# A change to a kernel

A Trainium2 kernel in Tile for eight cores. Each change is traced through the code before it is run; then its result is given, and at the end why.

## The inputs

From the reference program:

~~~python
kernel_name = 'mk_prb_d1_jaxref_r4_b65854'
~~~

The reference program's inputs, by name, type and shape, before any split over the cores:

~~~text
L0_attn_x: bfloat16 [2, 2048, 512]
L0_attn_in_proj_w: bfloat16 [2048, 512]
L0_attn_conv_w: bfloat16 [1024, 4]
L0_attn_conv_b: bfloat16 [1024]
L0_attn_x_proj_w: bfloat16 [1296, 1024]
L0_attn_dt_proj_w: bfloat16 [16, 16]
L0_attn_dt_proj_b: bfloat16 [16]
L0_attn_A_log: bfloat16 [16]
L0_attn_D: bfloat16 [16]
L0_attn_out_proj_w: bfloat16 [512, 1024]
L0_ffn_w1: bfloat16 [1408, 512]
L0_ffn_w2: bfloat16 [1408, 512]
L0_ffn_w3: bfloat16 [512, 1408]
~~~

## The kernel

This version passes the check below.

~~~python
import numpy as np
import ml_dtypes
from concourse import mybir
import concourse.bass as bass
BF = mybir.dt.bfloat16
F32 = mybir.dt.float32
AF = mybir.ActivationFunctionType
OP = mybir.AluOpType
PS = bass.MemoryType.PSUM
AX = mybir.AxisListType
def input_shard_spec():
    eight = (("core_a", "core_b", "hbm"), None)
    return {
        "L0_attn_in_proj_w": eight,
        "L0_ffn_w1": eight,
        "L0_ffn_w2": eight,
        "L0_ffn_w3": eight,
        "L0_attn_out_proj_w": eight,
    }
def _consts():
    bf = ml_dtypes.bfloat16
    k = np.arange(128)
    tri = (k[:, None] <= k[None, :]).astype(np.float32)
    cbf = np.concatenate([np.eye(128, dtype=np.float32), tri], axis=1).astype(bf)
    col = np.arange(2048) // 128
    r = np.arange(64)
    ind = np.where(((r % 32)[:, None] == col[None, :]) & (r % 32 < 16)[:, None], -1.0, 0.0).astype(bf)
    lsel = np.zeros((8, 512), np.float32)
    for e in range(2):
        for c in range(4):
            lsel[e * 4 + c, c * 128:(c + 1) * 128] = 1.0
    pc = np.zeros((8, 8), np.float32)
    for rank in range(8):
        q = rank % 4
        pc[rank, 0] = 1.0 if q > 0 else 0.0
        for j in range(3):
            pc[rank, 1 + j] = 0.0 if j < q else -30000.0
        pc[rank, 4] = 1.0 if q > 1 else 0.0
        pc[rank, 5] = 1.0 if q > 2 else 0.0
    return tri, cbf, ind, lsel.astype(bf), pc
def kernel(tc, ins, outs):
    nc = tc.nc
    out = outs[0].rearrange("b s d -> (b s) d")
    x = ins["L0_attn_x"].rearrange("b s d -> (b s) d")
    win, wxp = ins["L0_attn_in_proj_w"], ins["L0_attn_x_proj_w"]
    tri_d, cbf_d, ind_d, lsel_d, pc_d = (nc.inline_tensor(a, name=n) for a, n in zip(
        _consts(), ("k_tri", "k_cbf", "k_ind", "k_lsel", "k_pc")))
    stg = nc.dram_tensor("stg", [8, 128, 1056], BF)
    cst_d = nc.dram_tensor("cst_d", [2, 16, 512], BF)
    V, A, G, T, S = nc.vector, nc.scalar, nc.gpsimd, nc.tensor, nc.sync
    def heads(ap, n=8):
        return ap.rearrange("p (h q) -> p h q", h=n)
    def over(ap, n=8):
        return ap.unsqueeze(2).to_broadcast([128, n, 64])
    with (
        tc.tile_pool(name="P", bufs=1) as P,
        tc.tile_pool(name="W", bufs=2) as W,
        tc.tile_pool(name="mm", bufs=5, space=PS) as MM,
        tc.tile_pool(name="sm", bufs=3, space=PS) as SM,
    ):
        e_win = [P.tile([128, 8, 512], BF, name=f"e_win{i}", tag=f"t_win{i}") for i in range(2)]
        e_wx = P.tile([128, 8, 1024], BF, name="e_wx", tag="t_wx")
        e_wbc = P.tile([128, 8, 256], BF, name="e_wbc", tag="t_m3")
        e_w12 = P.tile([128, 8, 1408], BF, name="e_w12")
        e_w3o = P.tile([128, 8, 1216], BF, name="e_w3o")
        e_gam = P.tile([128, 8, 4], F32, name="e_gam")
        outg = nc.dram_tensor("outg", [4, 8, 128, 512], BF)
        shared = [e_win[0][:], e_win[1][:], e_wx[:], e_wbc[:], e_w12[:], e_w3o[:], e_gam[:], stg[:], outg[:]]
        with (
            tc.collective(replica_groups=[list(range(8))], shared_outs=shared, sems=12) as cc,
            tc.manual_schedule(engines={mybir.EngineType.PE, mybir.EngineType.Activation, mybir.EngineType.DVE,
                                        mybir.EngineType.Pool}),
        ):
            sems = list(cc.sems)
            def bcast(dst, src, acq=None, pat="R p f -> S p R f"):
                s = sems.pop(0)
                inc = cc.remote_dma_broadcast_einops(dst, src, remote_sem=s, repeat=pat)
                cc.wait_inc(s, inc, acquire=[dst if acq is None else acq])
            A.preload_act_table_set("natural_log_exp_and_others")
            pid = S.partition_id()
            natw = P.tile([128, 2, 512], BF, name="natw", tag="t_xd0")
            cbf = P.tile([128, 256], BF, name="cbf")
            ident, trib = cbf[:, 0:128], cbf[:, 128:256]
            A.dma_start(out=cbf[:], in_=cbf_d[:, :])
            A.dma_start(out=natw[:], in_=win.rearrange("(i p) d -> p i d", p=128))
            nat12 = P.tile([88, 4, 512], BF, name="nat12", tag="t_m0")
            nat3 = P.tile([64, 1408], BF, name="nat3")
            nato = P.tile([64, 1024], BF, name="nato")
            xt = P.tile([128, 5, 512], BF, name="xt")
            V.memset(xt[:, 4, :], 0.0)
            xr = x[bass.ds(pid * 512, 512), :].rearrange("(t p) d -> p t d", p=128)
            S.dma_start(out=xt[:, 0:2, :], in_=xr[:, 0:2])
            S.dma_start(out=xt[:, 2:4, :], in_=xr[:, 2:4])
            S.dma_start(out=xt[0:3, 4, :], in_=x[bass.ds((pid * 512 + 4093) % 4096, 3), :])
            pcb = P.tile([128, 8], F32, name="pcb")
            S.dma_start(out=pcb[:], in_=pc_d[bass.ds(pid, 1), :].to_broadcast([128, 8]))
            cwb = P.tile([128, 8, 4], BF, name="cwb")
            cbb = P.tile([128, 8], BF, name="cbb")
            S.dma_start(out=nat12[:, 0:2, :], in_=ins["L0_ffn_w1"].rearrange("(b p) d -> p b d", p=88))
            S.dma_start(out=nat12[:, 2:4, :], in_=ins["L0_ffn_w2"].rearrange("(b p) d -> p b d", p=88))
            with nc.allow_non_contiguous_dma(reason="small weights"):
                S.dma_start(out=cwb[:], in_=ins["L0_attn_conv_w"].rearrange("(m p) k -> p m k", p=128))
                S.dma_start(out=cbb[:], in_=ins["L0_attn_conv_b"][:].rearrange("(m p) -> p m", p=128))
            S.dma_start(out=nat3[:], in_=ins["L0_ffn_w3"][:, :])
            natx = P.tile([128, 1024], BF, name="natx", tag="t_f0")
            natbc = P.tile([32, 1024], BF, name="natbc", tag="t_f2")
            S.dma_start(out=natbc[:], in_=wxp[bass.ds(pid * 32 + 1040, 32), :])
            S.dma_start(out=natx[:], in_=wxp[bass.ds(pid * 128, 128), :])
            wdt = P.tile([16, 1024], BF, name="wdt")
            dtwT = P.tile([16, 16], BF, name="dtwT")
            rows = P.tile([128, 48], BF, name="rows")
            with nc.allow_non_contiguous_dma(reason="small weights"):
                S.dma_start(out=wdt[:], in_=wxp[1024:1040, :])
                S.dma_start(out=dtwT[:], in_=ins["L0_attn_dt_proj_w"].rearrange("h r -> r h"))
            for i, nm in enumerate(("L0_attn_dt_proj_b", "L0_attn_A_log", "L0_attn_D")):
                S.dma_start(out=rows[:, i * 16:(i + 1) * 16], in_=ins[nm][:].partition_broadcast(128))
            S.dma_start(out=nato[:], in_=ins["L0_attn_out_proj_w"][:, :])
            tri = P.tile([128, 128], F32, name="tri")
            S.dma_start(out=tri[:], in_=tri_d[:, :])
            ones = P.tile([128, 128], F32, name="ones")
            V.memset(ones[:], 1.0)
            rx = P.tile([72, 2048], BF, name="rx")
            S.dma_start(out=rx[0:64, :], in_=ind_d[:, :])
            lx = P.tile([72, 512], BF, name="lx")
            V.memset(lx[:], 0.0)
            S.dma_start(out=lx[64:72, :], in_=lsel_d[:, :])
            gs = P.tile([128, 4], F32, name="gs")
            V.memset(gs[:], 0.0)
            junk = P.tile([88, 1408], BF, name="junk", tag="t_xd2")
            for i in range(2):
                pt = SM.tile([128, 512], BF, name="pt", tag="s")
                for kt in range(4):
                    T.transpose(pt[:, kt * 128:(kt + 1) * 128], natw[:, i, kt * 128:(kt + 1) * 128], ident)
                mw = P.tile([128, 512], BF, name=f"mw{i}")
                A.copy(mw[:], pt[:])
                bcast(e_win[i][:], mw[:])
            st = P.tile([128, 5, 6], F32, name="st")
            mv = P.tile([128, 5, 2], F32, name="mv")
            rstd = P.tile([128, 5], F32, name="rstd")
            xn = P.tile([128, 5, 512], BF, name="xn", tag="t_m2")
            xT = P.tile([128, 4, 512], BF, name="xT")
            xTh = P.tile([128, 4, 4], BF, name="xTh")
            def ln(lo, hi):
                for t in range(lo, hi):
                    V.bn_stats(out=st[:, t, :], in_=xt[:, t, :])
                for t in range(lo, hi):
                    V.bn_aggr(out=mv[:, t, :], in_=st[:, t, :])
                V.tensor_scalar(rstd[:, lo:hi], mv[:, lo:hi, 1], 1e-5, None, OP.add)
                A.activation(rstd[:, lo:hi], rstd[:, lo:hi], AF.Ln)
                A.activation(rstd[:, lo:hi], rstd[:, lo:hi], AF.Exp, scale=-0.5)
            def xnorm(t):
                V.tensor_scalar(xn[:, t, :], xt[:, t, :], mv[:, t, 0:1], rstd[:, t:t + 1], OP.subtract, OP.mult)
            def xtrans(hf):
                pt = SM.tile([128, 4, 256], BF, name="pt", tag="s")
                for t in range(2):
                    for kt in range(4):
                        T.transpose(pt[:, kt, t * 128:(t + 1) * 128],
                                    xn[:, hf * 2 + t, kt * 128:(kt + 1) * 128], ident)
                return pt
            def gpart(i):
                if i < 2:
                    A.activation(junk[:, 0:1024].rearrange("p (a b) -> p a b", a=2), nat12[:, 2 * i:2 * i + 2, :],
                                 AF.Abs, accum_out=gs[0:88, i:i + 1])
                else:
                    A.activation(junk[0:64, :], nat3[:], AF.Abs, accum_out=gs[0:64, 2:3])
            ln(0, 4)
            xnorm(0)
            xnorm(1)
            p0 = xtrans(0)
            xnorm(2)
            xnorm(3)
            V.tensor_copy(xT[:, :, 0:256], p0[:])
            p1 = xtrans(1)
            A.copy(xT[:, :, 256:512], p1[:])
            V.bn_stats(out=st[:, 4, :], in_=xt[:, 4, :])
            V.bn_aggr(out=mv[:, 4, :], in_=st[:, 4, :])
            V.tensor_scalar(rstd[:, 4:5], mv[:, 4:5, 1], 1e-5, None, OP.add)
            A.activation(rstd[:, 4:5], rstd[:, 4:5], AF.Ln)
            A.activation(rstd[:, 4:5], rstd[:, 4:5], AF.Exp, scale=-0.5)
            gpart(0)
            gpart(1)
            V.tensor_scalar(rstd[:, 4:5], rstd[:, 4:5], pcb[:, 0:1], None, OP.mult)
            xnorm(4)
            pt = SM.tile([128, 4, 4], BF, name="pt", tag="s")
            for kt in range(4):
                T.transpose(pt[:, kt, :], xn[0:4, 4, kt * 128:(kt + 1) * 128], ident[0:4, 0:4])
            V.tensor_copy(xTh[:], pt[:])
            cw = P.tile([128, 8, 4], F32, name="cw")
            cb = P.tile([128, 8], F32, name="cb")
            rowf = P.tile([128, 48], F32, name="rowf")
            V.tensor_copy(cw[:], cwb[:])
            V.tensor_copy(cb[:], cbb[:])
            def wi(z, m, kt):
                return e_win[m % 2][:, z * 4 + m // 2, kt * 128:(kt + 1) * 128]
            xb = P.tile([128, 8, 520], BF, name="xb", tag="t_m1")
            xbr = P.tile([128, 8, 512], BF, name="xbr", tag="t_xbr")
            sz = P.tile([128, 8, 512], BF, name="sz")
            dtW = P.tile([128, 8, 16], BF, name="dtW")
            mwx = P.tile([128, 8, 128], BF, name="mwx", tag="t_f1")
            mwbc = P.tile([128, 32, 8], BF, name="mwbc")
            conv = []
            def halo(par):
                ph = SM.tile([128, 4, 4], F32, name="ph", tag="s")
                for i in range(4):
                    for kt in range(4):
                        T.matmul(ph[:, i, :], lhsT=wi(0, 2 * i + par, kt), rhs=xTh[:, kt, :], start=kt == 0, stop=kt == 3)
                V.tensor_copy(xb[:, par:8:2, 1:4], ph[:, :, 0:3])
            def in_x(m):
                pm = MM.tile([128, 512], F32, name="pm", tag="m")
                for kt in range(4):
                    T.matmul(pm[:], lhsT=wi(0, m, kt), rhs=xT[:, kt, :], start=kt == 0, stop=kt == 3)
                A.copy(xb[:, m, 4:516], pm[:])
                t3 = W.tile([128, 512], BF, name="t3", tag="b1k", bufs=8)
                A.activation(t3[:], pm[:], AF.Identity, scale=cw[:, m, 3:4], bias=cb[:, m:m + 1])
                tk = []
                for k in range(3):
                    t_ = W.tile([128, 512], BF, name=f"t{k}", tag="b1k", bufs=8)
                    V.tensor_scalar(t_[:], xb[:, m, 1 + k:513 + k], cw[:, m, k:k + 1], None, OP.mult)
                    tk.append(t_)
                V.tensor_tensor(tk[0][:], tk[0][:], tk[1][:], OP.add)
                V.tensor_tensor(tk[2][:], tk[2][:], t3[:], OP.add)
                V.tensor_tensor(tk[0][:], tk[0][:], tk[2][:], OP.add)
                conv.append((m, tk[0]))
            def silu_x():
                m, t_ = conv.pop(0)
                A.activation(xbr[:, m, :], t_[:], AF.Silu)
            def in_z(m):
                pm = MM.tile([128, 512], F32, name="pm", tag="m")
                for kt in range(4):
                    T.matmul(pm[:], lhsT=wi(1, m, kt), rhs=xT[:, kt, :], start=kt == 0, stop=kt == 3)
                A.activation(sz[:, m, :], pm[:], AF.Silu)
            halo(0)
            A.preload_act_table_set("silu_and_others")
            in_x(0)
            in_x(2)
            gpart(2)
            bcast(e_gam[:], gs[:])
            silu_x()
            in_x(4)
            silu_x()
            in_x(6)
            silu_x()
            pt = SM.tile([128, 8, 32], BF, name="pt", tag="s")
            for kt in range(8):
                T.transpose(pt[:, kt, :], natbc[:, kt * 128:(kt + 1) * 128], ident[0:32, 0:32])
            A.copy(mwbc[:].rearrange("p i k -> p k i"), pt[:])
            bcast(e_wbc[:], mwbc[:].rearrange("p a b -> p (a b)"))
            halo(1)
            in_x(1)
            silu_x()
            pt = SM.tile([128, 8, 128], BF, name="pt", tag="s")
            for kt in range(8):
                T.transpose(pt[:, kt, :], natx[:, kt * 128:(kt + 1) * 128], ident)
            A.copy(mwx[:], pt[:])
            bcast(e_wx[:], mwx[:].rearrange("p a b -> p (a b)"))
            in_x(3)
            silu_x()
            in_x(5)
            silu_x()
            in_x(7)
            silu_x()
            V.tensor_copy(rowf[:], rows[:])
            in_z(0)
            silu_x()
            in_z(2)
            pw = SM.tile([128, 8, 16], F32, name="pw", tag="s")
            for kt in range(8):
                T.matmul(pw[:, kt, :], lhsT=wdt[:, kt * 128:(kt + 1) * 128], rhs=dtwT[:], start=True, stop=True)
            V.tensor_copy(dtW[:], pw[:])
            gsum = P.tile([128, 4], F32, name="gsum")
            thr = P.tile([128, 4], F32, name="thr")
            nthr = P.tile([128, 4], F32, name="nthr")
            V.tensor_reduce(gsum[:], e_gam[:].rearrange("p r k -> p k r"), AX.X, OP.add)
            pg = SM.tile([128, 4], F32, name="pg", tag="s")
            T.matmul(pg[:], lhsT=ones[:], rhs=gsum[:], start=True, stop=True)
            V.tensor_scalar(thr[:], pg[:], 1.0 / 720896.0, 1e-8, OP.mult, OP.add)
            V.tensor_scalar(nthr[:], thr[:], -0.5, None, OP.mult)
            V.tensor_scalar(thr[:], thr[:], 0.5, None, OP.mult)
            in_z(4)
            in_z(6)
            in_z(1)
            in_z(3)
            qt = P.tile([88, 3456], BF, name="qt", tag="t_win1")
            q12 = qt[:, 0:2048].rearrange("p (a b) -> p a b", a=4)
            q3 = qt[0:64, 2048:3456]
            Drow = P.tile([128, 1024], BF, name="Drow")
            for i in range(2):
                q_, w_ = q12[:, 2 * i:2 * i + 2, :], nat12[:, 2 * i:2 * i + 2, :]
                V.tensor_scalar(q_, w_, thr[0:88, i:i + 1], None, OP.is_gt)
                V.scalar_tensor_tensor(q_, w_, nthr[0:88, i:i + 1], q_, OP.is_lt, OP.subtract)
            G.tensor_scalar(q3, nat3[:], thr[0:64, 2:3], None, OP.is_gt)
            G.tensor_copy(heads(Drow[:], 16), over(rowf[:, 32:48], 16))
            in_z(5)
            in_z(7)
            def quant12():
                mw12 = P.tile([128, 16, 4, 2, 11], BF, name="mw12", tag="t_m3")
                for hf in range(2):
                    pt = SM.tile([128, 2, 352], BF, name="pt", tag="s")
                    for k in range(2):
                        kt = hf * 2 + k
                        for a in range(4):
                            T.transpose(pt[:, k, a * 88:(a + 1) * 88], q12[:, a, kt * 128:(kt + 1) * 128],
                                        ident[0:88, 0:88])
                        V.tensor_scalar(mw12[:, :, kt].rearrange("p i w j -> p w i j"),
                                        pt[:, k, :].rearrange("p (w i j) -> p w i j", w=2, i=16), -1.0, None, OP.mult)
                bcast(e_w12[:], mw12[:].rearrange("p a b c d -> p (a b c d)"))
            def quant3():
                V.scalar_tensor_tensor(q3, nat3[:], nthr[0:64, 2:3], q3, OP.is_lt, OP.subtract)
                mw3o = P.tile([128, 19, 64], BF, name="mw3o", tag="t_m1")
                q3v = q3.rearrange("p (h j) -> p j h", j=11)
                pt = SM.tile([128, 8, 64], BF, name="pt", tag="s")
                for j in range(8):
                    T.transpose(pt[:, j, :], nato[:, j * 128:(j + 1) * 128], ident[0:64, 0:64])
                A.copy(mw3o[:, 11:19, :], pt[:])
                pt = SM.tile([128, 11, 64], BF, name="pt", tag="s")
                for j in range(11):
                    T.transpose(pt[:, j, :], q3v[:, j], ident[0:64, 0:64])
                V.tensor_scalar(mw3o[:, 0:11, :], pt[:], -0.5, None, OP.mult)
                bcast(e_w3o[:], mw3o[:].rearrange("p a b -> p (a b)"))
            wxv = e_wx[:].rearrange("p r (k c) -> p r k c", k=8)
            wbcv = e_wbc[:].rearrange("p r (i k) -> p (r i) k", k=8)
            kord = (0, 2, 4, 6, 1, 3, 5, 7)
            pd = SM.tile([128, 4, 16], F32, name="pd", tag="s")
            for t in range(4):
                for kt in kord:
                    T.matmul(pd[:, t, :], lhsT=xbr[:, kt, t * 128:(t + 1) * 128], rhs=dtW[:, kt, :],
                             start=kt == 0, stop=kt == 7)
            v = P.tile([128, 4, 16], F32, name="v")
            V.tensor_tensor(v[:], pd[:], rowf[:, 0:16].unsqueeze(1).to_broadcast([128, 4, 16]), OP.add)
            av = P.tile([128, 4, 16], F32, name="av")
            nA = P.tile([128, 16], F32, name="nA")
            A.preload_act_table_set("natural_log_exp_and_others")
            A.activation(nA[:], rowf[:, 16:32], AF.Exp)
            A.activation(av[:], v[:], AF.Abs)
            A.activation(av[:], av[:], AF.Exp, scale=-1.0)
            A.activation(av[:], av[:], AF.Ln, bias=1.0)
            dt = P.tile([128, 4, 16], F32, name="dt")
            V.scalar_tensor_tensor(dt[:], v[:], 0.0, av[:], OP.max, OP.add)
            a_ = P.tile([128, 4, 16], F32, name="a_")
            V.scalar_tensor_tensor(a_[:], dt[:], -1.0, nA[:].unsqueeze(1).to_broadcast([128, 4, 16]), OP.mult, OP.mult)
            bc = []
            for i in range(2):
                pm = MM.tile([128, 512], F32, name="pm", tag="m")
                for kt in kord:
                    T.matmul(pm[:], lhsT=wbcv[:, i * 128:(i + 1) * 128, kt], rhs=xbr[:, kt, :],
                             start=kt == 0, stop=kt == 7)
                t_ = P.tile([128, 512], BF, name=f"bc{i}")
                A.copy(t_[:], pm[:])
                bc.append(t_)
            BT, CT = bc
            Xdt, Xw, DX, F, M = [], [], [], [None], []
            def x_proj(t):
                xd = P.tile([128, 1024], BF, name=f"xd{t}", tag=f"t_xd{t}")
                xw = P.tile([128, 1024], BF, name=f"xw{t}", tag=f"t_xw{t}")
                dx = P.tile([128, 1024], BF, name=f"dx{t}")
                for g in range(2):
                    gs_ = slice(g * 512, (g + 1) * 512)
                    pm = MM.tile([128, 512], F32, name="pm", tag="m")
                    for kt in range(8):
                        T.matmul(pm[:], lhsT=xbr[:, kt, t * 128:(t + 1) * 128], rhs=wxv[:, 4 * g:4 * g + 4, kt, :],
                                 start=kt == 0, stop=kt == 7)
                    xp = W.tile([128, 512], BF, name="xp", tag="b1k", bufs=8)
                    A.copy(xp[:], pm[:])
                    hs = slice(t * 16 + 8 * g, t * 16 + 8 * g + 8)
                    V.tensor_tensor(heads(xw[:, gs_]), heads(pm[:]), over(wdt_[:, hs]), OP.mult)
                    V.tensor_tensor(heads(xd[:, gs_]), heads(pm[:]), over(dt[:, t, 8 * g:8 * g + 8]), OP.mult)
                    G.tensor_tensor(dx[:, gs_], xp[:], Drow[:, gs_], OP.mult)
                Xdt.append(xd)
                Xw.append(xw)
                DX.append(dx)
            def state(c):
                dst = msg[:, 0:1024] if c == 3 else P.tile([128, 1024], BF, name=f"F{c + 1}", tag=f"t_f{c}")[:]
                for g in range(2):
                    gs_ = slice(g * 512, (g + 1) * 512)
                    pm = MM.tile([128, 512], F32, name="pm", tag="m")
                    T.matmul(pm[:], lhsT=Btok[:, c, :], rhs=Xw[c][:, gs_], start=True, stop=True)
                    if c == 0:
                        A.copy(dst[:, gs_], pm[:])
                    else:
                        tmp = W.tile([128, 512], F32, name="ftmp", tag="f2k", bufs=6)
                        G.tensor_tensor(heads(tmp[:]), heads(F[c][:, gs_]), over(dch[:, c, 8 * g:8 * g + 8]), OP.mult)
                        V.tensor_tensor(dst[:, gs_], tmp[:], pm[:], OP.add)
                F.append(dst)
            def scores(i):
                c, g = divmod(i, 4)
                if g == 0:
                    M.append(P.tile([128, 2048], BF, name=f"M{c}", tag=f"t_m{(0, 2, 3, 1)[c]}"))
                gs_ = slice(g * 512, (g + 1) * 512)
                pm = MM.tile([128, 512], F32, name="pm", tag="m")
                T.matmul(pm[:], lhsT=lx[:, c * 128:(c + 1) * 128], rhs=rx[:, gs_], start=True, stop=True)
                r_ = W.tile([128, 512], F32, name="r_", tag="f2k", bufs=6)
                A.activation(r_[:], pm[:], AF.Relu, scale=-1.0)
                l_ = W.tile([128, 512], BF, name="l_", tag="b1k", bufs=8)
                A.activation(l_[:], r_[:], AF.Exp, scale=-1.0)
                V.tensor_tensor(heads(M[c][:, gs_], 4), heads(l_[:], 4),
                                Gm[:, c, :].unsqueeze(1).to_broadcast([128, 4, 128]), OP.mult)
            hid = P.tile([128, 11, 512], BF, name="hid", tag="t_wx")
            w12v = e_w12[:].rearrange("p r (i k w j) -> p (r i) k w j", k=4, w=2, j=11)
            def ffn(j):
                p1 = MM.tile([128, 512], F32, name="pm", tag="m")
                p2 = MM.tile([128, 512], F32, name="pm", tag="m")
                for w_, p_ in ((0, p1), (1, p2)):
                    for kt in range(4):
                        T.matmul(p_[:], lhsT=w12v[:, :, kt, w_, j], rhs=xT[:, kt, :], start=kt == 0, stop=kt == 3)
                th = W.tile([128, 512], BF, name="th", tag="b1k", bufs=8)
                A.activation(th[:], p1[:], AF.Tanh, scale=0.5)
                V.scalar_tensor_tensor(hid[:, j, :], th[:], 1.0, p2[:], OP.add, OP.mult)
            quant12()
            pcs = SM.tile([128, 2, 64], F32, name="pcs", tag="s")
            af = a_[:].rearrange("p c h -> p (c h)")
            T.matmul(pcs[:, 0, :], lhsT=tri[:], rhs=af, start=True, stop=True)
            T.matmul(pcs[:, 1, :], lhsT=ones[:], rhs=af, start=True, stop=True)
            pct = SM.tile([16, 512], F32, name="pct", tag="s")
            for c in range(4):
                T.matmul(pct[:, c * 128:(c + 1) * 128], lhsT=a_[:, c, :], rhs=tri[:], start=True, stop=True)
            cs = P.tile([128, 2, 64], F32, name="cs")
            V.tensor_copy(cs[:], pcs[:])
            V.tensor_copy(lx[0:16, :], pct[:])
            V.tensor_tensor(lx[32:48, :], pct[:], lx[0:16, :], OP.subtract)
            S.dma_start(out=cst_d[0], in_=lx[0:16, :])
            S.dma_start(out=cst_d[1], in_=lx[32:48, :])
            for e in range(2):
                S.dma_start(out=rx[64 + 4 * e:68 + 4 * e, :].rearrange("c (h l) -> c h l", h=16),
                            in_=cst_d[e].rearrange("h (c l) -> c h l", c=4))
            wdec = P.tile([128, 64], F32, name="wdec")
            V.tensor_tensor(wdec[:], cs[:, 1, :], cs[:, 0, :], OP.subtract)
            A.activation(wdec[:], wdec[:], AF.Exp)
            wdt_ = P.tile([128, 64], F32, name="wdt_")
            V.tensor_tensor(wdt_[:], wdec[:], dt[:].rearrange("p c h -> p (c h)"), OP.mult)
            dch = P.tile([128, 4, 16], F32, name="dch")
            A.activation(dch[:].rearrange("p c h -> p (c h)"), cs[:, 1, :], AF.Exp)
            ecs = P.tile([128, 64], F32, name="ecs")
            A.activation(ecs[:], cs[:, 0, :], AF.Exp)
            msg = P.tile([128, 1056], BF, name="msg")
            V.tensor_reduce(msg[:, 1024:1056].bitcast(F32), cs[:, 1, :].rearrange("p (c h) -> p h c", c=4), AX.X, OP.add)
            pch = P.tile([128, 4, 16], F32, name="pch")
            V.tensor_copy(pch[:, 1, :], cs[:, 1, 0:16])
            for c in range(2, 4):
                V.tensor_tensor(pch[:, c, :], pch[:, c - 1, :], cs[:, 1, (c - 1) * 16:c * 16], OP.add)
            A.activation(pch[:, 1:4, :], pch[:, 1:4, :], AF.Exp)
            Btok = P.tile([128, 4, 128], BF, name="Btok")
            pt = SM.tile([128, 4, 128], BF, name="pt", tag="s")
            for c in range(4):
                T.transpose(pt[:, c, :], BT[:, c * 128:(c + 1) * 128], ident)
            A.copy(Btok[:], pt[:])
            Gm = P.tile([128, 4, 128], BF, name="Gm")
            x_proj(0)
            pgm = SM.tile([128, 4, 128], F32, name="pgm", tag="s")
            for c in range(4):
                cs_ = slice(c * 128, (c + 1) * 128)
                T.matmul(pgm[:, c, :], lhsT=BT[:, cs_], rhs=CT[:, cs_], start=True, stop=True)
            V.tensor_tensor(Gm[:], pgm[:], trib.unsqueeze(1).to_broadcast([128, 4, 128]), OP.mult)
            quant3()
            x_proj(1)
            state(0)
            scores(0)
            scores(1)
            x_proj(2)
            state(1)
            for i in range(2, 5):
                scores(i)
            x_proj(3)
            state(2)
            for i in range(5, 7):
                scores(i)
            ffn(0)
            state(3)
            bcast(stg[:], msg[:], pat="R p f -> S R p f")
            for j in range(1, 6):
                ffn(j)
                scores(6 + j)
            sin = P.tile([128, 3, 1056], BF, name="sin")
            S.dma_start(out=sin[:], in_=stg[bass.ds((pid // 4) * 4, 3), :, :].rearrange("r p f -> p r f"))
            Tj = [sin[:, j, 1024:1056].bitcast(F32) for j in range(3)]
            ew = P.tile([128, 3, 16], F32, name="ew")
            V.tensor_scalar(ew[:, 0, :], Tj[1], pcb[:, 4:5], pcb[:, 1:2], OP.mult, OP.add)
            V.scalar_tensor_tensor(ew[:, 0, :], Tj[2], pcb[:, 5:6], ew[:, 0, :], OP.mult, OP.add)
            V.tensor_scalar(ew[:, 1, :], Tj[2], pcb[:, 5:6], pcb[:, 2:3], OP.mult, OP.add)
            V.tensor_scalar(ew[:, 2, :], Tj[2], 0.0, pcb[:, 3:4], OP.mult, OP.add)
            A.activation(ew[:], ew[:], AF.Exp)
            Sc = [P.tile([128, 1024], BF, name=f"S{c}", tag=f"t_xw{c}") for c in range(4)]
            def carry0(g):
                gs_ = slice(g * 512, (g + 1) * 512)
                tj = []
                for j in range(3):
                    t_ = W.tile([128, 512], F32, name="t0", tag="f2k", bufs=6)
                    (G if j == 1 else V).tensor_tensor(heads(t_[:]), heads(sin[:, j, gs_]),
                                                       over(ew[:, j, 8 * g:8 * g + 8]), OP.mult)
                    tj.append(t_)
                V.tensor_tensor(tj[0][:], tj[0][:], tj[2][:], OP.add)
                V.tensor_tensor(Sc[0][:, gs_], tj[0][:], tj[1][:], OP.add)
            def carry(c, g):
                gs_ = slice(g * 512, (g + 1) * 512)
                E = V if g == 0 else G
                t_ = W.tile([128, 512], F32, name="t0", tag="f2k", bufs=6)
                E.tensor_tensor(heads(t_[:]), heads(Sc[0][:, gs_]), over(pch[:, c, 8 * g:8 * g + 8]), OP.mult)
                E.tensor_tensor(Sc[c][:, gs_], t_[:], F[c][:, gs_], OP.add)
            Yg = P.tile([128, 8, 512], BF, name="Yg", tag="t_xbr")
            w3v = e_w3o[:].rearrange("p r (j i) -> p j r i", j=19)
            outv = out.rearrange("(r t p) d -> t r p d", t=4, p=128)
            YX = []
            YXall = P.tile([128, 4, 1024], BF, name="yx", tag="t_win0")
            def y_off(c):
                yx = YXall[:, c, :]
                for g in range(2):
                    gs_ = slice(g * 512, (g + 1) * 512)
                    po = MM.tile([128, 512], F32, name="pm", tag="m")
                    T.matmul(po[:], lhsT=CT[:, c * 128:(c + 1) * 128], rhs=Sc[c][:, gs_], start=True, stop=True)
                    yt = W.tile([128, 512], BF, name="yt", tag="b1k", bufs=8)
                    V.tensor_tensor(heads(yt[:]), heads(po[:]), over(ecs[:, c * 16 + 8 * g:c * 16 + 8 * g + 8]), OP.mult)
                    G.tensor_tensor(yx[:, gs_], yt[:], DX[c][:, gs_], OP.add)
                YX.append(yx)
            def y_all(c):
                cs_ = slice(c * 128, (c + 1) * 128)
                for hf in range(2):
                    py = MM.tile([128, 4, 128], F32, name="py", tag="m")
                    for jj in range(4):
                        j = 4 * hf + jj
                        T.matmul(py[:, jj, :], lhsT=YX[c][:, j * 128:(j + 1) * 128], rhs=ident, start=True, stop=False,
                                 skip_group_check=True)
                        for h2 in range(2):
                            h = 2 * j + h2
                            T.matmul(py[64 * h2:64 * h2 + 64, jj, :], lhsT=Xdt[c][:, h * 64:(h + 1) * 64],
                                     rhs=M[c][:, h * 128:(h + 1) * 128], start=False, stop=True, skip_group_check=True)
                    V.tensor_tensor(Yg[:, 4 * hf:4 * hf + 4, cs_], py[:], sz[:, 4 * hf:4 * hf + 4, cs_], OP.mult)
            PO = []
            def ffn_down(t):
                po = MM.tile([128, 512], F32, name="pm", tag="m")
                for j in range(11):
                    T.matmul(po[:], lhsT=hid[:, j, t * 128:(t + 1) * 128], rhs=w3v[:, j], start=j == 0, stop=False)
                PO.append(po)
            def o_proj(t):
                po = PO[t]
                for j in range(8):
                    T.matmul(po[:], lhsT=Yg[:, j, t * 128:(t + 1) * 128], rhs=w3v[:, 11 + j], start=False, stop=j == 7)
                o_ = W.tile([128, 512], BF, name="o_", tag="b1k", bufs=8)
                V.tensor_tensor(o_[:], po[:], xt[:, t, :], OP.add)
                bcast(outg[t], o_[:], pat="R p f -> S R p f")
                S.dma_start(out=outv[t], in_=outg[t])
            carry0(0)
            carry0(1)
            ffn(6)
            scores(12)
            for c in range(1, 4):
                carry(c, 0)
                carry(c, 1)
                ffn(6 + c)
                scores(12 + c)
            y_off(0)
            ffn(10)
            y_off(1)
            ffn_down(0)
            y_all(0)
            ffn_down(1)
            y_off(2)
            y_all(1)
            o_proj(0)
            ffn_down(2)
            y_off(3)
            y_all(2)
            o_proj(1)
            ffn_down(3)
            y_all(3)
            o_proj(2)
            o_proj(3)
~~~

## The check

Each version is built for the chip and then run in the instruction-level simulator with its race detector on. The run must end, and the outputs must be finite and agree with the reference within bounds. A version can fail by a data race, a semaphore race, a deadlock, NaN or inf, wrong values, a read of memory that it has not written, or a refusal by the build. The simulator fills memory that was never written with NaN and refuses most reads of bytes that still belong to an earlier tile. Tile gives a tile its slot at its first write; tiles of one tag take their slots in the order in which the code first writes them, while other ready work may be reordered; a deadlock over slots is found when the kernel is built. The race detector takes semaphore waits and drains, with what follows from them, as order. Queue order serves between TensorE's matmuls and transposes, except in the row-tile case below; on another engine it does not order a compute instruction's write after an earlier compute instruction's read, whatever the distance. It also counts as data races, when nothing orders them, two engines on one PSUM bank and 32-partition quadrant, reads included; two matmuls from different row tiles of one tiling mode into one bank and quadrant; and two Pool instructions in which different Q7 cores both read or both write the same 16 partitions, the cores being counted from each operand's start partition. A wait on an engine's compute instruction covers its earlier compute instructions. Most reads of SBUF or PSUM bytes last written under another tensor's name are refused, padding included.

## Change 1, to the kernel above

~~~diff
--- before.py
+++ after.py
@@ -89,41 +89,42 @@
             xt = P.tile([128, 5, 512], BF, name="xt")
             V.memset(xt[:, 4, :], 0.0)
             xr = x[bass.ds(pid * 512, 512), :].rearrange("(t p) d -> p t d", p=128)
-            S.dma_start(out=xt[:, 0:2, :], in_=xr[:, 0:2])
-            S.dma_start(out=xt[:, 2:4, :], in_=xr[:, 2:4])
-            S.dma_start(out=xt[0:3, 4, :], in_=x[bass.ds((pid * 512 + 4093) % 4096, 3), :])
             pcb = P.tile([128, 8], F32, name="pcb")
-            S.dma_start(out=pcb[:], in_=pc_d[bass.ds(pid, 1), :].to_broadcast([128, 8]))
-            cwb = P.tile([128, 8, 4], BF, name="cwb")
-            cbb = P.tile([128, 8], BF, name="cbb")
-            S.dma_start(out=nat12[:, 0:2, :], in_=ins["L0_ffn_w1"].rearrange("(b p) d -> p b d", p=88))
-            S.dma_start(out=nat12[:, 2:4, :], in_=ins["L0_ffn_w2"].rearrange("(b p) d -> p b d", p=88))
-            with nc.allow_non_contiguous_dma(reason="small weights"):
-                S.dma_start(out=cwb[:], in_=ins["L0_attn_conv_w"].rearrange("(m p) k -> p m k", p=128))
-                S.dma_start(out=cbb[:], in_=ins["L0_attn_conv_b"][:].rearrange("(m p) -> p m", p=128))
-            S.dma_start(out=nat3[:], in_=ins["L0_ffn_w3"][:, :])
+            cwr = P.tile([8, 5, 128], BF, name="cwr")
             natx = P.tile([128, 1024], BF, name="natx", tag="t_f0")
             natbc = P.tile([32, 1024], BF, name="natbc", tag="t_f2")
-            S.dma_start(out=natbc[:], in_=wxp[bass.ds(pid * 32 + 1040, 32), :])
-            S.dma_start(out=natx[:], in_=wxp[bass.ds(pid * 128, 128), :])
             wdt = P.tile([16, 1024], BF, name="wdt")
             dtwT = P.tile([16, 16], BF, name="dtwT")
             rows = P.tile([128, 48], BF, name="rows")
-            with nc.allow_non_contiguous_dma(reason="small weights"):
-                S.dma_start(out=wdt[:], in_=wxp[1024:1040, :])
-                S.dma_start(out=dtwT[:], in_=ins["L0_attn_dt_proj_w"].rearrange("h r -> r h"))
-            for i, nm in enumerate(("L0_attn_dt_proj_b", "L0_attn_A_log", "L0_attn_D")):
-                S.dma_start(out=rows[:, i * 16:(i + 1) * 16], in_=ins[nm][:].partition_broadcast(128))
-            S.dma_start(out=nato[:], in_=ins["L0_attn_out_proj_w"][:, :])
+            S.dma_start(out=xt[0:3, 4, :], in_=x[bass.ds((pid * 512 + 4093) % 4096, 3), :])
+            S.dma_start(out=xt[:, 0:2, :], in_=xr[:, 0:2])
+            S.dma_start(out=xt[:, 2:4, :], in_=xr[:, 2:4])
+            S.dma_start(out=cwr[:, 0:4, :].rearrange("m a b -> m (a b)"),
+                        in_=ins["L0_attn_conv_w"].rearrange("(m p) k -> m (p k)", p=128))
+            S.dma_start(out=cwr[:, 4, :], in_=ins["L0_attn_conv_b"][:].rearrange("(m p) -> m p", p=128))
+            S.dma_start(out=pcb[:], in_=pc_d[bass.ds(pid, 1), :].to_broadcast([128, 8]))
+            A.dma_start(out=nat12[:, 0:2, :], in_=ins["L0_ffn_w1"].rearrange("(b p) d -> p b d", p=88))
+            A.dma_start(out=nat12[:, 2:4, :], in_=ins["L0_ffn_w2"].rearrange("(b p) d -> p b d", p=88))
+            def late_loads(gate):
+                A.copy(nat3[0:1, 0:1], gate)
+                S.dma_start(out=nat3[:], in_=ins["L0_ffn_w3"][:, :])
+                S.dma_start(out=natbc[:], in_=wxp[bass.ds(pid * 32 + 1040, 32), :])
+                S.dma_start(out=natx[:], in_=wxp[bass.ds(pid * 128, 128), :])
+                with nc.allow_non_contiguous_dma(reason="small weights"):
+                    S.dma_start(out=wdt[:], in_=wxp[1024:1040, :])
+                    S.dma_start(out=dtwT[:], in_=ins["L0_attn_dt_proj_w"].rearrange("h r -> r h"))
+                for i, nm in enumerate(("L0_attn_dt_proj_b", "L0_attn_A_log", "L0_attn_D")):
+                    S.dma_start(out=rows[:, i * 16:(i + 1) * 16], in_=ins[nm][:].partition_broadcast(128))
+                S.dma_start(out=nato[:], in_=ins["L0_attn_out_proj_w"][:, :])
+                S.dma_start(out=tri[:], in_=tri_d[:, :])
+                S.dma_start(out=rx[0:64, :], in_=ind_d[:, :])
+                S.dma_start(out=lx[64:72, :], in_=lsel_d[:, :])
             tri = P.tile([128, 128], F32, name="tri")
-            S.dma_start(out=tri[:], in_=tri_d[:, :])
             ones = P.tile([128, 128], F32, name="ones")
             V.memset(ones[:], 1.0)
             rx = P.tile([72, 2048], BF, name="rx")
-            S.dma_start(out=rx[0:64, :], in_=ind_d[:, :])
             lx = P.tile([72, 512], BF, name="lx")
             V.memset(lx[:], 0.0)
-            S.dma_start(out=lx[64:72, :], in_=lsel_d[:, :])
             gs = P.tile([128, 4], F32, name="gs")
             V.memset(gs[:], 0.0)
             junk = P.tile([88, 1408], BF, name="junk", tag="t_xd2")
@@ -133,21 +134,21 @@
                     T.transpose(pt[:, kt * 128:(kt + 1) * 128], natw[:, i, kt * 128:(kt + 1) * 128], ident)
                 mw = P.tile([128, 512], BF, name=f"mw{i}")
                 A.copy(mw[:], pt[:])
+                if i == 0:
+                    late_loads(mw[0:1, 0:1])
                 bcast(e_win[i][:], mw[:])
+            pcw = SM.tile([128, 5, 8], BF, name="pcw", tag="s")
+            for k in range(5):
+                src = cwr[:, 0:4, :].rearrange("m a b -> m (a b)").rearrange("m (p k) -> m k p", k=4)[:, k] if k < 4 \
+                    else cwr[:, 4, :]
+                T.transpose(pcw[:, k, :], src, ident[0:8, 0:8])
+            cw = P.tile([128, 5, 8], F32, name="cw")
             st = P.tile([128, 5, 6], F32, name="st")
             mv = P.tile([128, 5, 2], F32, name="mv")
             rstd = P.tile([128, 5], F32, name="rstd")
             xn = P.tile([128, 5, 512], BF, name="xn", tag="t_m2")
             xT = P.tile([128, 4, 512], BF, name="xT")
             xTh = P.tile([128, 4, 4], BF, name="xTh")
-            def ln(lo, hi):
-                for t in range(lo, hi):
-                    V.bn_stats(out=st[:, t, :], in_=xt[:, t, :])
-                for t in range(lo, hi):
-                    V.bn_aggr(out=mv[:, t, :], in_=st[:, t, :])
-                V.tensor_scalar(rstd[:, lo:hi], mv[:, lo:hi, 1], 1e-5, None, OP.add)
-                A.activation(rstd[:, lo:hi], rstd[:, lo:hi], AF.Ln)
-                A.activation(rstd[:, lo:hi], rstd[:, lo:hi], AF.Exp, scale=-0.5)
             def xnorm(t):
                 V.tensor_scalar(xn[:, t, :], xt[:, t, :], mv[:, t, 0:1], rstd[:, t:t + 1], OP.subtract, OP.mult)
             def xtrans(hf):
@@ -163,7 +164,18 @@
                                  AF.Abs, accum_out=gs[0:88, i:i + 1])
                 else:
                     A.activation(junk[0:64, :], nat3[:], AF.Abs, accum_out=gs[0:64, 2:3])
-            ln(0, 4)
+            V.bn_stats(out=st[:, 4, :], in_=xt[:, 4, :])
+            for t in range(4):
+                V.bn_stats(out=st[:, t, :], in_=xt[:, t, :])
+            for t in range(5):
+                V.bn_aggr(out=mv[:, t, :], in_=st[:, t, :])
+            V.tensor_scalar(rstd[:], mv[:, :, 1], 1e-5, None, OP.add)
+            gpart(0)
+            A.activation(rstd[:], rstd[:], AF.Ln)
+            A.activation(rstd[:], rstd[:], AF.Exp, scale=-0.5)
+            gpart(1)
+            A.preload_act_table_set("silu_and_others")
+            V.tensor_copy(cw[:], pcw[:])
             xnorm(0)
             xnorm(1)
             p0 = xtrans(0)
@@ -171,25 +183,14 @@
             xnorm(3)
             V.tensor_copy(xT[:, :, 0:256], p0[:])
             p1 = xtrans(1)
-            A.copy(xT[:, :, 256:512], p1[:])
-            V.bn_stats(out=st[:, 4, :], in_=xt[:, 4, :])
-            V.bn_aggr(out=mv[:, 4, :], in_=st[:, 4, :])
-            V.tensor_scalar(rstd[:, 4:5], mv[:, 4:5, 1], 1e-5, None, OP.add)
-            A.activation(rstd[:, 4:5], rstd[:, 4:5], AF.Ln)
-            A.activation(rstd[:, 4:5], rstd[:, 4:5], AF.Exp, scale=-0.5)
-            gpart(0)
-            gpart(1)
+            V.tensor_copy(xT[:, :, 256:512], p1[:])
             V.tensor_scalar(rstd[:, 4:5], rstd[:, 4:5], pcb[:, 0:1], None, OP.mult)
             xnorm(4)
             pt = SM.tile([128, 4, 4], BF, name="pt", tag="s")
             for kt in range(4):
                 T.transpose(pt[:, kt, :], xn[0:4, 4, kt * 128:(kt + 1) * 128], ident[0:4, 0:4])
             V.tensor_copy(xTh[:], pt[:])
-            cw = P.tile([128, 8, 4], F32, name="cw")
-            cb = P.tile([128, 8], F32, name="cb")
             rowf = P.tile([128, 48], F32, name="rowf")
-            V.tensor_copy(cw[:], cwb[:])
-            V.tensor_copy(cb[:], cbb[:])
             def wi(z, m, kt):
                 return e_win[m % 2][:, z * 4 + m // 2, kt * 128:(kt + 1) * 128]
             xb = P.tile([128, 8, 520], BF, name="xb", tag="t_m1")
@@ -210,12 +211,14 @@
                 for kt in range(4):
                     T.matmul(pm[:], lhsT=wi(0, m, kt), rhs=xT[:, kt, :], start=kt == 0, stop=kt == 3)
                 A.copy(xb[:, m, 4:516], pm[:])
+                if m < 2:
+                    halo(m)
                 t3 = W.tile([128, 512], BF, name="t3", tag="b1k", bufs=8)
-                A.activation(t3[:], pm[:], AF.Identity, scale=cw[:, m, 3:4], bias=cb[:, m:m + 1])
+                G.tensor_scalar(t3[:], xb[:, m, 4:516], cw[:, 3, m:m + 1], cw[:, 4, m:m + 1], OP.mult, OP.add)
                 tk = []
                 for k in range(3):
                     t_ = W.tile([128, 512], BF, name=f"t{k}", tag="b1k", bufs=8)
-                    V.tensor_scalar(t_[:], xb[:, m, 1 + k:513 + k], cw[:, m, k:k + 1], None, OP.mult)
+                    V.tensor_scalar(t_[:], xb[:, m, 1 + k:513 + k], cw[:, k, m:m + 1], None, OP.mult)
                     tk.append(t_)
                 V.tensor_tensor(tk[0][:], tk[0][:], tk[1][:], OP.add)
                 V.tensor_tensor(tk[2][:], tk[2][:], t3[:], OP.add)
@@ -229,12 +232,8 @@
                 for kt in range(4):
                     T.matmul(pm[:], lhsT=wi(1, m, kt), rhs=xT[:, kt, :], start=kt == 0, stop=kt == 3)
                 A.activation(sz[:, m, :], pm[:], AF.Silu)
-            halo(0)
-            A.preload_act_table_set("silu_and_others")
             in_x(0)
             in_x(2)
-            gpart(2)
-            bcast(e_gam[:], gs[:])
             silu_x()
             in_x(4)
             silu_x()
@@ -245,7 +244,6 @@
                 T.transpose(pt[:, kt, :], natbc[:, kt * 128:(kt + 1) * 128], ident[0:32, 0:32])
             A.copy(mwbc[:].rearrange("p i k -> p k i"), pt[:])
             bcast(e_wbc[:], mwbc[:].rearrange("p a b -> p (a b)"))
-            halo(1)
             in_x(1)
             silu_x()
             pt = SM.tile([128, 8, 128], BF, name="pt", tag="s")
@@ -259,40 +257,45 @@
             silu_x()
             in_x(7)
             silu_x()
-            V.tensor_copy(rowf[:], rows[:])
             in_z(0)
-            silu_x()
+            gpart(2)
+            bcast(e_gam[:], gs[:])
             in_z(2)
+            silu_x()
+            in_z(4)
+            in_z(6)
+            in_z(1)
             pw = SM.tile([128, 8, 16], F32, name="pw", tag="s")
             for kt in range(8):
                 T.matmul(pw[:, kt, :], lhsT=wdt[:, kt * 128:(kt + 1) * 128], rhs=dtwT[:], start=True, stop=True)
             V.tensor_copy(dtW[:], pw[:])
+            V.tensor_copy(rowf[:], rows[:])
+            in_z(3)
+            in_z(5)
+            in_z(7)
             gsum = P.tile([128, 4], F32, name="gsum")
             thr = P.tile([128, 4], F32, name="thr")
             nthr = P.tile([128, 4], F32, name="nthr")
-            V.tensor_reduce(gsum[:], e_gam[:].rearrange("p r k -> p k r"), AX.X, OP.add)
-            pg = SM.tile([128, 4], F32, name="pg", tag="s")
-            T.matmul(pg[:], lhsT=ones[:], rhs=gsum[:], start=True, stop=True)
-            V.tensor_scalar(thr[:], pg[:], 1.0 / 720896.0, 1e-8, OP.mult, OP.add)
-            V.tensor_scalar(nthr[:], thr[:], -0.5, None, OP.mult)
-            V.tensor_scalar(thr[:], thr[:], 0.5, None, OP.mult)
-            in_z(4)
-            in_z(6)
-            in_z(1)
-            in_z(3)
             qt = P.tile([88, 3456], BF, name="qt", tag="t_win1")
             q12 = qt[:, 0:2048].rearrange("p (a b) -> p a b", a=4)
             q3 = qt[0:64, 2048:3456]
             Drow = P.tile([128, 1024], BF, name="Drow")
-            for i in range(2):
-                q_, w_ = q12[:, 2 * i:2 * i + 2, :], nat12[:, 2 * i:2 * i + 2, :]
-                V.tensor_scalar(q_, w_, thr[0:88, i:i + 1], None, OP.is_gt)
-                V.scalar_tensor_tensor(q_, w_, nthr[0:88, i:i + 1], q_, OP.is_lt, OP.subtract)
-            G.tensor_scalar(q3, nat3[:], thr[0:64, 2:3], None, OP.is_gt)
-            G.tensor_copy(heads(Drow[:], 16), over(rowf[:, 32:48], 16))
-            in_z(5)
-            in_z(7)
+            def quant():
+                V.tensor_reduce(gsum[:], e_gam[:].rearrange("p r k -> p k r"), AX.X, OP.add)
+                pg = SM.tile([128, 4], F32, name="pg", tag="s")
+                T.matmul(pg[:], lhsT=ones[:], rhs=gsum[:], start=True, stop=True)
+                V.tensor_scalar(thr[:], pg[:], 1.0 / 720896.0, 1e-8, OP.mult, OP.add)
+                V.tensor_scalar(nthr[:], thr[:], -0.5, None, OP.mult)
+                V.tensor_scalar(thr[:], thr[:], 0.5, None, OP.mult)
+                for i in range(2):
+                    G.tensor_scalar(q12[:, 2 * i:2 * i + 2, :], nat12[:, 2 * i:2 * i + 2, :], thr[0:88, i:i + 1], None,
+                                    OP.is_gt)
+                G.tensor_copy(heads(Drow[:], 16), over(rowf[:, 32:48], 16))
+                G.tensor_scalar(q3, nat3[:], thr[0:64, 2:3], None, OP.is_gt)
             def quant12():
+                for i in range(2):
+                    V.scalar_tensor_tensor(q12[:, 2 * i:2 * i + 2, :], nat12[:, 2 * i:2 * i + 2, :], nthr[0:88, i:i + 1],
+                                           q12[:, 2 * i:2 * i + 2, :], OP.is_lt, OP.subtract)
                 mw12 = P.tile([128, 16, 4, 2, 11], BF, name="mw12", tag="t_m3")
                 for hf in range(2):
                     pt = SM.tile([128, 2, 352], BF, name="pt", tag="s")
@@ -405,7 +408,7 @@
                 th = W.tile([128, 512], BF, name="th", tag="b1k", bufs=8)
                 A.activation(th[:], p1[:], AF.Tanh, scale=0.5)
                 V.scalar_tensor_tensor(hid[:, j, :], th[:], 1.0, p2[:], OP.add, OP.mult)
-            quant12()
+            quant()
             pcs = SM.tile([128, 2, 64], F32, name="pcs", tag="s")
             af = a_[:].rearrange("p c h -> p (c h)")
             T.matmul(pcs[:, 0, :], lhsT=tri[:], rhs=af, start=True, stop=True)
@@ -450,9 +453,10 @@
                 cs_ = slice(c * 128, (c + 1) * 128)
                 T.matmul(pgm[:, c, :], lhsT=BT[:, cs_], rhs=CT[:, cs_], start=True, stop=True)
             V.tensor_tensor(Gm[:], pgm[:], trib.unsqueeze(1).to_broadcast([128, 4, 128]), OP.mult)
-            quant3()
+            quant12()
             x_proj(1)
             state(0)
+            quant3()
             scores(0)
             scores(1)
             x_proj(2)
~~~

### Trace

1. The hunks, in diff order.
 - Loads: `cwb`/`cbb` go, `cwr` [8,5,128] comes; `nat12` moves to the ACT queue; the loads of `nat3`, `natbc`, `natx`, `wdt`, `dtwT`, `rows`, `nato`, `tri`, `rx` and `lx` move into `late_loads(gate)`.
 - Win loop: calls `late_loads` at i=0. After it, five transposes fill `pcw` (SM tag "s") and `cw` becomes [128,5,8].
 - `ln` goes; one five-column layer norm replaces it, `gpart(0/1)` and the silu preload move, and VectorE copies `p1`.
 - `in_x`: `halo(m)` runs inside for m<2; `t3` is made on Pool from `xb`.
 - `gpart(2)`, the `e_gam` broadcast, `pw`/`dtW`/`rowf` and the z projections are reordered.
 - `quant()` splits off and puts is_gt for q12 on Pool; `quant12` follows Gm and `quant3` follows `state(0)`.

2. Does `late_loads` use names before they exist? It reads `tri`, `rx` and `lx`, assigned lower in the same function. The call `late_loads(mw[0:1, 0:1])` lies in the win loop, below all three. Both `nat3[0:1, 0:1]` and the gate are [1,1] bf16 in SBUF, and the gate was just written by `A.copy(mw[:], pt[:])`. The `nat3` DMA rewrites that element, a write-after-write that Tile tracks. `lx[64:72]` is loaded after `V.memset(lx[:], 0.0)`, so the memset cannot wipe it. `rx` rows 64..71 still come from the `cst_d` loads.

3. Can the gate close a cycle? It needs mw0, which needs `pt`, `natw` and `cbf`, all loaded from ACT ahead of it. `nat12` needs nothing. `cwr`, `xt` and `pcb` are issued ahead of the gated DMAs. ACT does not wait for a late load before `gpart(2)` or the `mwbc` copy, both far after the gate. No cycle.

4. Shapes of `cwr`. `conv_w` (1024,4) viewed as "(m p) k -> m (p k)" is [8,512]; the destination `cwr[:, 0:4, :]` flattened is [8,512], contiguous. `conv_b` is [8,128] into `cwr[:, 4, :]`. For k=0, "m (p k) -> m k p" selects elements 0,4,..,508: 128 values of step 4. For k=3 the offsets are 3..511. For k=4 the contiguous bias is taken. Each transpose is [8,128] to [128,8] with `ident[0:8, 0:8]`. Output offsets are 16k bytes, with eight bf16 each: unit step, even length, 4-byte aligned, the case in which the Trainium skill (PSUM) says each element lands at its own address. A transpose clears bits in the bank but not data, so earlier columns survive. All start on partition 0: one row tile, one engine.
 `V.tensor_copy(cw[:], pcw[:])` then reads 40 written values per partition. `cw[:, k, m:m+1]` is tap k of channel m*128+p, as the old `cw[:, m, k]` was; `cw[:, 4, m:m+1]` is the bias.

5. SM slots (3). Order: pt0, pt1, pcw, p0, p1, pt for xTh, ph. p0 takes pt0's slot after mw0's copy; p1 takes pt1's. The xTh tile takes pcw's slot, and the copy into `cw` comes before `xnorm(0)` on VectorE, so it is free. MM 5 + SM 3 = 8 banks, unchanged.

6. Layer norm. `bn_stats` covers t=4 and 0..3, so all five rows of `st` are written before `bn_aggr`. `xt[:, 4, :]` has the memset plus three loaded rows; elsewhere variance is 0 and rstd is finite. `rstd[:, 4:5]` is multiplied by `pcb` before `xnorm(4)`. Ln and Exp precede `preload_act_table_set("silu_and_others")`; after it come Copy, Silu and `gpart(2)`'s Abs until the next preload ahead of `nA`. The Trainium skill (ScalarE) names abs among the functions every set carries.

7. Is every column of `xb` written before its read? `in_x(0)`: ACT writes 4:516, `halo(0)` writes 1:4 for m=0,2,4,6, then the taps read 1:513, 2:514, 3:515 and Pool reads 4:516. `in_x(2)`, (4), (6) find their halo done. `in_x(1)` calls `halo(1)` for 1,3,5,7, and `in_x(7)` finds it. `xTh` is written before `in_x(0)`. Column 0 is never read.
 Pool's operand is SBUF, not PSUM, so the move off `pm` is needed and present. `t3` takes two fp32 [128,1] scalars, and all partitions start at 0, so Q7 cores keep their own 16. Only bf16 rounding of `pm` is new, small.

8. Tag b1k, 8 slots, four per `in_x`: t3, t0, t1, t2. `in_x(0)` and `in_x(2)` fill eight. `in_x(4)` needs four free slots, and m=0's four can serve: t3, t1, t2 end with the adds, and t0 with `silu_x()`, which precedes `in_x(4)`. A middle trip, `in_x(1)`: silu(4) has run and m=6 alone is pending. At the end, `silu_x()` for 7 comes after `in_z(2)`; eight silus against eight convolutions. Nothing else takes the tag before `x_proj(0)`. Pool's t3 reads only `xb` and `cw`, so likely no slot cycle.

9. Collective semaphores: win 2, wbc, wx, gam, w12, w3o, msg, outg 4 = 12 against `sems=12`. The order changes identically on all cores. `gs` is complete when broadcast, since gpart 0, 1 and 2 precede it. `quant()` reads `e_gam` after the `wait_inc(..., acquire=[dst])` inside `bcast`. `e_gam` shares its slot with nothing.

10. Shared slots.
 - t_win1: `qt` is first written in `quant()`, after `in_z(7)`.
 - t_m3: `mw12` follows the BT/CT matmuls on `e_wbc`; M2 comes at `scores(8)`.
 - t_m0: M0 comes at `scores(0)`, after `quant12`'s last read of `nat12`.
 - t_m1: `mw3o` follows all reads of `xb`; M3 comes at `scores(12)`.
 - t_f0: F1 in `state(0)` follows the `natx` transposes.
 - t_xd2: xd2 follows `gpart(2)`.

 `rowf` and `dtW` are written before `pd` and `v`. `Drow` is filled in `quant()` before `x_proj(0)` multiplies it.

11. quant math: is_gt on Pool with `thr`, then is_lt minus q on VectorE, the same formula. The halves of q12 and q3 each have their is_gt before their subtract. Pool waits on `thr`, VectorE later on Pool; Pool's is_gt instructions wait for nothing in `quant12`. `q3` and q12 start at partition 0 with `nat3` and `nat12`.
 PE: `x_proj(1)` after `quant12`, `state(0)` before `quant3`; `ffn(0)` stays behind both broadcasts. `xw` and `Btok` exist by `state(0)`.

12. Space in bytes per partition. win tags 16384; t_wx 16384; t_m3 4096; e_w12 22528; e_w3o 19456; e_gam 128; t_xd0 2048; cbf 512; t_m0 4096; nat3 and nato 4864; xt 5120; pcb 32: 95648. t_f0, t_f2, wdt 6144; dtwT and rows 128; tri and ones 1024; rx 4096; lx 1024; gs 32; t_xd2 2816; mw 2048; st, mv, rstd 224; t_m2 5120; xT and xTh 4128; cw 160; rowf 192: 122784. t_m1 8320; xbr and sz 16384; dtW 256; t_f1 2048; mwbc 512; gsum, thr, nthr 96; Drow 2048; v, av, dt, a_, nA 1088; bc 2048; xd1 and xd3 4096; xw 8192; dx 8192: 176064. cs, wdec, wdt_, dch, ecs 1536; msg 2112; pch 256; Btok and Gm 2048; sin 6336; ew 192; W 8192+12288: 209024. `cwr` adds 1280: 210304. The limit is about 208 KiB, so about 2,500 remain.

13. Weighing: no fault found. The riskiest new access is Pool's read of `xb[:, m, 4:516]` into a slot-counted t3, closed by `A.copy(xb[:, m, 4:516], pm[:])` before it and by `silu_x()` ahead of `in_x(4)`. What remains is the narrow space margin and unseen collective internals. The version should pass.

Verdict before the run: it passes the check (chance of passing: 84 in 100).

### Result

The version passed the check.

## Why change 1 passed

A near version read memory that it had not written, or went out of bounds:

~~~text
concourse.bass_interp.WorkerFailure: Worker process crashed during simulation: 1 (exit code 1), 2 (exit code 1), 3 (exit code 1), 4 (exit code 1), 5 (exit code 1), 6 (exit code 1), 7 (exit code 1), 8 (exit code 1)
Worker 1 raised RuntimeError: Attempt to read data for sbuf tensor xb_248 (id: 42) accessed memory that's partially uninitialized
(The other workers' errors are in this exception's `raised`, and on stderr.)
~~~

From that version to this one:

~~~diff
--- before.py
+++ after.py
@@ -212,4 +212,6 @@
                     T.matmul(pm[:], lhsT=wi(0, m, kt), rhs=xT[:, kt, :], start=kt == 0, stop=kt == 3)
                 A.copy(xb[:, m, 4:516], pm[:])
+                if m < 2:
+                    halo(m)
                 t3 = W.tile([128, 512], BF, name="t3", tag="b1k", bufs=8)
                 G.tensor_scalar(t3[:], xb[:, m, 4:516], cw[:, 3, m:m + 1], cw[:, 4, m:m + 1], OP.mult, OP.add)
@@ -232,5 +234,4 @@
                 A.activation(sz[:, m, :], pm[:], AF.Silu)
             in_x(0)
-            halo(0)
             in_x(2)
             silu_x()
@@ -244,5 +245,4 @@
             A.copy(mwbc[:].rearrange("p i k -> p k i"), pt[:])
             bcast(e_wbc[:], mwbc[:].rearrange("p a b -> p (a b)"))
-            halo(1)
             in_x(1)
             silu_x()
~~~

The place most easily broken is the left edge of `xb`. `A.copy(xb[:, m, 4:516], pm[:])` never writes columns 1 to 3. Only `halo` does, through `V.tensor_copy(xb[:, par:8:2, 1:4], ph[:, :, 0:3])`, for four values of m at once. The taps read `xb[:, m, 1 + k:513 + k]` for k = 0, 1, 2, so each of them touches columns that only the halo fills.

In this version `if m < 2: halo(m)` stands inside `in_x`, after the copy and before the taps. `in_x(0)` fills m = 0, 2, 4, 6, and `in_x(1)` fills 1, 3, 5, 7 before m = 3, 5, 7 are reached.

The near version called `halo(0)` after `in_x(0)`, so the taps of m = 0 were traced before any write of columns 1 to 3. Tile orders accesses as the code traces them, so nothing made those reads wait for the later write. `halo(1)` did stand ahead of `in_x(1)` there. The message names `xb_248` as "partially uninitialized", which fits a row whose columns from 4 on were written; the reading instruction is not named, but in the near version's code the taps of m = 0 are the only reads of `xb` that stand before a write of their bytes.

The deciding rule is the check's refusal to read unwritten bytes. In the kernel before the change `halo(0)` stood ahead of `in_x(0)`.

On a chip. No chip run of this version is shown, and a pass in the simulator leaves that open.

The trace in hindsight. The forecast was right. Step 7 decided it: the halo lies between the copy and the taps, and column 0 is never read. The last step ranked Pool's read of columns 4 to 515 as riskiest, though the near fault lay in the taps' columns 1 to 3. Step 9's count of collective semaphores holds: 2 + 1 + 1 + 1 + 1 + 1 + 1 + 4 = 12. Step 3 has one slip of wording, since `pt` is filled by TensorE's transposes and not loaded from ACT; its conclusion stands. Step 12's itemised sum, 210304 against about 208 KiB, left a doubt about space, which the passing build settles. Step 13 left the collective internals unseen; the run settles them for the check only.

To carry over. When the routine that fills a tile's border moves relative to the loop that writes its interior, check that each border column is written in code order before the first tap that reads it, for every index one call covers.
